# Sharing layer 0's low-part subtraction between GpSimd and VectorE, with per-engine semaphores and a revised x1 hand-off

A Trainium2 kernel in raw Bass, reviewed for correctness before it was run.

## The reference

~~~python
import numpy as np
import jax
import jax.numpy as jnp
def _softmax(x, axis=-1):
    return jax.nn.softmax(x, axis=axis)
def _gelu(x):
    return jax.nn.gelu(x, approximate=True)
def _silu(x):
    return jax.nn.silu(x)
def _sigmoid(x):
    return jax.nn.sigmoid(x)
def _layernorm(x, axis=-1, eps=1e-05):
    m = jnp.mean(x, axis=axis, keepdims=True)
    v = jnp.var(x, axis=axis, keepdims=True)
    return (x - m) / jnp.sqrt(v + eps)
def _scatter_add(tgt, idx, src, axis=0):
    return tgt.at[idx].add(src)
def _segment_sum(src, seg, n):
    return jax.ops.segment_sum(src, seg, n)
kernel_name = 'mk_dlrm_tower_d1_rec_r8_c48d35'
def setup_inputs(seed: int=0):
    np.random.seed(seed)
    _w = jnp.asarray
    def _rec_inputs():
        import jax
        import jax.numpy as jnp
        _tk = jax.random.key(seed)
        dense_ctx = jax.random.normal(jax.random.fold_in(_tk, 190), (1024, 16), jnp.float32)
        ids = jnp.stack([jax.random.randint(jax.random.fold_in(_tk, 200 + f), (1024,), 0, v, jnp.int32) for f, v in enumerate([125000, 1250, 1000, 1250, 125000, 12500, 1250, 125000, 1000, 1250, 12500, 1000, 125000, 125000, 1250, 12500, 1000, 125000, 1250, 1000, 12500, 125000, 1250, 1000, 125000, 12500, 1250, 1250, 12500, 12500, 12500, 1250, 1000, 125000, 125000, 125000, 1250, 12500, 125000])], axis=1)
        tbl_0 = 0.05 * jax.random.normal(jax.random.fold_in(_tk, 500 + 0), (125000, 16), jnp.float32)
        tbl_1 = 0.05 * jax.random.normal(jax.random.fold_in(_tk, 500 + 1), (1250, 16), jnp.float32)
        tbl_2 = 0.05 * jax.random.normal(jax.random.fold_in(_tk, 500 + 2), (1000, 16), jnp.float32)
        tbl_3 = 0.05 * jax.random.normal(jax.random.fold_in(_tk, 500 + 3), (1250, 16), jnp.float32)
        tbl_4 = 0.05 * jax.random.normal(jax.random.fold_in(_tk, 500 + 4), (125000, 16), jnp.float32)
        tbl_5 = 0.05 * jax.random.normal(jax.random.fold_in(_tk, 500 + 5), (12500, 16), jnp.float32)
        tbl_6 = 0.05 * jax.random.normal(jax.random.fold_in(_tk, 500 + 6), (1250, 16), jnp.float32)
        tbl_7 = 0.05 * jax.random.normal(jax.random.fold_in(_tk, 500 + 7), (125000, 16), jnp.float32)
        tbl_8 = 0.05 * jax.random.normal(jax.random.fold_in(_tk, 500 + 8), (1000, 16), jnp.float32)
        tbl_9 = 0.05 * jax.random.normal(jax.random.fold_in(_tk, 500 + 9), (1250, 16), jnp.float32)
        tbl_10 = 0.05 * jax.random.normal(jax.random.fold_in(_tk, 500 + 10), (12500, 16), jnp.float32)
        tbl_11 = 0.05 * jax.random.normal(jax.random.fold_in(_tk, 500 + 11), (1000, 16), jnp.float32)
        tbl_12 = 0.05 * jax.random.normal(jax.random.fold_in(_tk, 500 + 12), (125000, 16), jnp.float32)
        tbl_13 = 0.05 * jax.random.normal(jax.random.fold_in(_tk, 500 + 13), (125000, 16), jnp.float32)
        tbl_14 = 0.05 * jax.random.normal(jax.random.fold_in(_tk, 500 + 14), (1250, 16), jnp.float32)
        tbl_15 = 0.05 * jax.random.normal(jax.random.fold_in(_tk, 500 + 15), (12500, 16), jnp.float32)
        tbl_16 = 0.05 * jax.random.normal(jax.random.fold_in(_tk, 500 + 16), (1000, 16), jnp.float32)
        tbl_17 = 0.05 * jax.random.normal(jax.random.fold_in(_tk, 500 + 17), (125000, 16), jnp.float32)
        tbl_18 = 0.05 * jax.random.normal(jax.random.fold_in(_tk, 500 + 18), (1250, 16), jnp.float32)
        tbl_19 = 0.05 * jax.random.normal(jax.random.fold_in(_tk, 500 + 19), (1000, 16), jnp.float32)
        tbl_20 = 0.05 * jax.random.normal(jax.random.fold_in(_tk, 500 + 20), (12500, 16), jnp.float32)
        tbl_21 = 0.05 * jax.random.normal(jax.random.fold_in(_tk, 500 + 21), (125000, 16), jnp.float32)
        tbl_22 = 0.05 * jax.random.normal(jax.random.fold_in(_tk, 500 + 22), (1250, 16), jnp.float32)
        tbl_23 = 0.05 * jax.random.normal(jax.random.fold_in(_tk, 500 + 23), (1000, 16), jnp.float32)
        tbl_24 = 0.05 * jax.random.normal(jax.random.fold_in(_tk, 500 + 24), (125000, 16), jnp.float32)
        tbl_25 = 0.05 * jax.random.normal(jax.random.fold_in(_tk, 500 + 25), (12500, 16), jnp.float32)
        tbl_26 = 0.05 * jax.random.normal(jax.random.fold_in(_tk, 500 + 26), (1250, 16), jnp.float32)
        tbl_27 = 0.05 * jax.random.normal(jax.random.fold_in(_tk, 500 + 27), (1250, 16), jnp.float32)
        tbl_28 = 0.05 * jax.random.normal(jax.random.fold_in(_tk, 500 + 28), (12500, 16), jnp.float32)
        tbl_29 = 0.05 * jax.random.normal(jax.random.fold_in(_tk, 500 + 29), (12500, 16), jnp.float32)
        tbl_30 = 0.05 * jax.random.normal(jax.random.fold_in(_tk, 500 + 30), (12500, 16), jnp.float32)
        tbl_31 = 0.05 * jax.random.normal(jax.random.fold_in(_tk, 500 + 31), (1250, 16), jnp.float32)
        tbl_32 = 0.05 * jax.random.normal(jax.random.fold_in(_tk, 500 + 32), (1000, 16), jnp.float32)
        tbl_33 = 0.05 * jax.random.normal(jax.random.fold_in(_tk, 500 + 33), (125000, 16), jnp.float32)
        tbl_34 = 0.05 * jax.random.normal(jax.random.fold_in(_tk, 500 + 34), (125000, 16), jnp.float32)
        tbl_35 = 0.05 * jax.random.normal(jax.random.fold_in(_tk, 500 + 35), (125000, 16), jnp.float32)
        tbl_36 = 0.05 * jax.random.normal(jax.random.fold_in(_tk, 500 + 36), (1250, 16), jnp.float32)
        tbl_37 = 0.05 * jax.random.normal(jax.random.fold_in(_tk, 500 + 37), (12500, 16), jnp.float32)
        tbl_38 = 0.05 * jax.random.normal(jax.random.fold_in(_tk, 500 + 38), (125000, 16), jnp.float32)
        _rk = jax.random.fold_in(_tk, 7)
        W_top1 = 0.05 * jax.random.normal(jax.random.fold_in(_tk, 801), (400, 512), jnp.float32)
        W_top2 = 0.0441942 * jax.random.normal(jax.random.fold_in(_tk, 802), (512, 256), jnp.float32)
        W_top3 = 0.0625 * jax.random.normal(jax.random.fold_in(_tk, 803), (256, 1), jnp.float32)
        b_top1 = jnp.zeros((512,), jnp.float32)
        b_top2 = jnp.zeros((256,), jnp.float32)
        return (dense_ctx, ids, tbl_0, tbl_1, tbl_2, tbl_3, tbl_4, tbl_5, tbl_6, tbl_7, tbl_8, tbl_9, tbl_10, tbl_11, tbl_12, tbl_13, tbl_14, tbl_15, tbl_16, tbl_17, tbl_18, tbl_19, tbl_20, tbl_21, tbl_22, tbl_23, tbl_24, tbl_25, tbl_26, tbl_27, tbl_28, tbl_29, tbl_30, tbl_31, tbl_32, tbl_33, tbl_34, tbl_35, tbl_36, tbl_37, tbl_38, W_top1, b_top1, W_top2, b_top2, W_top3)
    dense_ctx, ids, tbl_0, tbl_1, tbl_2, tbl_3, tbl_4, tbl_5, tbl_6, tbl_7, tbl_8, tbl_9, tbl_10, tbl_11, tbl_12, tbl_13, tbl_14, tbl_15, tbl_16, tbl_17, tbl_18, tbl_19, tbl_20, tbl_21, tbl_22, tbl_23, tbl_24, tbl_25, tbl_26, tbl_27, tbl_28, tbl_29, tbl_30, tbl_31, tbl_32, tbl_33, tbl_34, tbl_35, tbl_36, tbl_37, tbl_38, W_top1, b_top1, W_top2, b_top2, W_top3 = _rec_inputs()
    def _L0_rec_setup():
        import jax, jax.numpy as jnp
        import numpy as np
        B, F0, D = (512, 39, 16)
        CIN = [128, 128, 128]
        def _cin_layer(X0, Xi, W, b):
            H = W.shape[0]
            F0_, Fi = (X0.shape[1], Xi.shape[1])
            Wr = W.reshape(H, F0_, Fi)
            return jnp.einsum('hjk,bjd,bkd->bhd', Wr, X0, Xi) + b[None, :, None]
        key = jax.random.key(seed)
        ks = jax.random.split(key, 4)
        x = jax.random.normal(ks[0], (B, F0, D), dtype=jnp.float32)
        fields = [F0] + CIN
        inp = {'embedded_features': x}
        for i in range(len(CIN)):
            cin = F0 * fields[i]
            cout = fields[i + 1]
            kw = jax.random.fold_in(ks[1], i)
            inp[f'W{i}'] = jax.random.normal(kw, (cout, cin), dtype=jnp.float32) / np.sqrt(cin)
            inp[f'b{i}'] = jnp.zeros((cout,), dtype=jnp.float32)
        return inp
    _L0_rec_all = _L0_rec_setup()
    _L0_rec_in = {k: v for k, v in _L0_rec_all.items() if k in ('W0', 'b0', 'W1', 'b1', 'W2', 'b2')}
    del _L0_rec_all
    return {'dense_ctx': dense_ctx, 'ids': ids, 'tbl_0': tbl_0, 'tbl_1': tbl_1, 'tbl_2': tbl_2, 'tbl_3': tbl_3, 'tbl_4': tbl_4, 'tbl_5': tbl_5, 'tbl_6': tbl_6, 'tbl_7': tbl_7, 'tbl_8': tbl_8, 'tbl_9': tbl_9, 'tbl_10': tbl_10, 'tbl_11': tbl_11, 'tbl_12': tbl_12, 'tbl_13': tbl_13, 'tbl_14': tbl_14, 'tbl_15': tbl_15, 'tbl_16': tbl_16, 'tbl_17': tbl_17, 'tbl_18': tbl_18, 'tbl_19': tbl_19, 'tbl_20': tbl_20, 'tbl_21': tbl_21, 'tbl_22': tbl_22, 'tbl_23': tbl_23, 'tbl_24': tbl_24, 'tbl_25': tbl_25, 'tbl_26': tbl_26, 'tbl_27': tbl_27, 'tbl_28': tbl_28, 'tbl_29': tbl_29, 'tbl_30': tbl_30, 'tbl_31': tbl_31, 'tbl_32': tbl_32, 'tbl_33': tbl_33, 'tbl_34': tbl_34, 'tbl_35': tbl_35, 'tbl_36': tbl_36, 'tbl_37': tbl_37, 'tbl_38': tbl_38, 'W_top1': W_top1, 'b_top1': b_top1, 'W_top2': W_top2, 'b_top2': b_top2, 'W_top3': W_top3, 'L0_rec_W0': _L0_rec_in['W0'], 'L0_rec_b0': _L0_rec_in['b0'], 'L0_rec_W1': _L0_rec_in['W1'], 'L0_rec_b1': _L0_rec_in['b1'], 'L0_rec_W2': _L0_rec_in['W2'], 'L0_rec_b2': _L0_rec_in['b2']}
def reference(dense_ctx, ids, tbl_0, tbl_1, tbl_2, tbl_3, tbl_4, tbl_5, tbl_6, tbl_7, tbl_8, tbl_9, tbl_10, tbl_11, tbl_12, tbl_13, tbl_14, tbl_15, tbl_16, tbl_17, tbl_18, tbl_19, tbl_20, tbl_21, tbl_22, tbl_23, tbl_24, tbl_25, tbl_26, tbl_27, tbl_28, tbl_29, tbl_30, tbl_31, tbl_32, tbl_33, tbl_34, tbl_35, tbl_36, tbl_37, tbl_38, W_top1, b_top1, W_top2, b_top2, W_top3, L0_rec_W0, L0_rec_b0, L0_rec_W1, L0_rec_b1, L0_rec_W2, L0_rec_b2):
    import jax
    import jax.numpy as jnp
    def _L0_rec_ref(embedded_features, W0, b0, W1, b1, W2, b2):
        import jax, jax.numpy as jnp
        import numpy as np
        B, F0, D = (512, 39, 16)
        CIN = [128, 128, 128]
        def _cin_layer(X0, Xi, W, b):
            H = W.shape[0]
            F0_, Fi = (X0.shape[1], Xi.shape[1])
            Wr = W.reshape(H, F0_, Fi)
            return jnp.einsum('hjk,bjd,bkd->bhd', Wr, X0, Xi) + b[None, :, None]
        X0 = embedded_features
        Ws = [(W0, b0), (W1, b1), (W2, b2)]
        Xi = X0
        res = []
        for W, b in Ws:
            Xi = _cin_layer(X0, Xi, W, b)
            res.append(Xi.sum(axis=2))
        return jnp.concatenate(res, axis=1)
    e = jnp.stack([tbl_0[ids[:, 0]], tbl_1[ids[:, 1]], tbl_2[ids[:, 2]], tbl_3[ids[:, 3]], tbl_4[ids[:, 4]], tbl_5[ids[:, 5]], tbl_6[ids[:, 6]], tbl_7[ids[:, 7]], tbl_8[ids[:, 8]], tbl_9[ids[:, 9]], tbl_10[ids[:, 10]], tbl_11[ids[:, 11]], tbl_12[ids[:, 12]], tbl_13[ids[:, 13]], tbl_14[ids[:, 14]], tbl_15[ids[:, 15]], tbl_16[ids[:, 16]], tbl_17[ids[:, 17]], tbl_18[ids[:, 18]], tbl_19[ids[:, 19]], tbl_20[ids[:, 20]], tbl_21[ids[:, 21]], tbl_22[ids[:, 22]], tbl_23[ids[:, 23]], tbl_24[ids[:, 24]], tbl_25[ids[:, 25]], tbl_26[ids[:, 26]], tbl_27[ids[:, 27]], tbl_28[ids[:, 28]], tbl_29[ids[:, 29]], tbl_30[ids[:, 30]], tbl_31[ids[:, 31]], tbl_32[ids[:, 32]], tbl_33[ids[:, 33]], tbl_34[ids[:, 34]], tbl_35[ids[:, 35]], tbl_36[ids[:, 36]], tbl_37[ids[:, 37]], tbl_38[ids[:, 38]]], axis=1)
    z = _L0_rec_ref(e, L0_rec_W0, L0_rec_b0, L0_rec_W1, L0_rec_b1, L0_rec_W2, L0_rec_b2)
    z = z.reshape(z.shape[0], -1)
    h = jnp.concatenate([z, dense_ctx], axis=1)
    h = jnp.maximum(h @ W_top1 + b_top1, 0.0)
    h = jnp.maximum(h @ W_top2 + b_top2, 0.0)
    y = h @ W_top3
    return y
_drawn_inputs = setup_inputs
def setup_inputs(seed=0):
    import zlib
    import numpy as np
    out = dict(_drawn_inputs(seed))
    spreads = {'b_top1': (0.0, 0.1),
     'b_top2': (0.0, 0.1),
     'L0_rec_b0': (0.0, 0.1),
     'L0_rec_b1': (0.0, 0.1),
     'L0_rec_b2': (0.0, 0.1)}
    factors = {'tbl_0': 8.0,
     'tbl_1': 5.805,
     'tbl_2': 4.934,
     'tbl_3': 7.056,
     'tbl_4': 8.0,
     'tbl_5': 8.0,
     'tbl_6': 8.0,
     'tbl_7': 6.799,
     'tbl_8': 8.0,
     'tbl_9': 8.0,
     'tbl_10': 8.0,
     'tbl_11': 6.719,
     'tbl_12': 8.0,
     'tbl_13': 8.0,
     'tbl_14': 4.221,
     'tbl_15': 5.35,
     'tbl_16': 8.0,
     'tbl_17': 8.0,
     'tbl_18': 8.0,
     'tbl_19': 5.767,
     'tbl_20': 7.303,
     'tbl_21': 8.0,
     'tbl_22': 8.0,
     'tbl_23': 8.0,
     'tbl_24': 8.0,
     'tbl_25': 7.191,
     'tbl_26': 5.788,
     'tbl_27': 8.0,
     'tbl_28': 8.0,
     'tbl_29': 8.0,
     'tbl_30': 6.374,
     'tbl_31': 6.127,
     'tbl_32': 8.0,
     'tbl_33': 6.992,
     'tbl_34': 8.0,
     'tbl_35': 7.558,
     'tbl_36': 8.0,
     'tbl_37': 6.434,
     'tbl_38': 8.0,
     'L0_rec_W0': 3.122}
    for name, (base, spread) in spreads.items():
        noise = np.random.default_rng([zlib.crc32(name.encode()), seed]).standard_normal(out[name].shape)
        drawn = base * np.exp(spread * noise) if base else spread * noise
        out[name] = jnp.asarray(drawn.astype(out[name].dtype))
    for name, factor in factors.items():
        out[name] = (out[name] * factor).astype(out[name].dtype)
    return out
~~~

## The kernel before

This version passed the check below.

~~~python
from contextlib import ExitStack
import concourse.bass as bass
from concourse import mybir
F32 = mybir.dt.float32
F32R = mybir.dt.float32r
I32 = mybir.dt.int32
ALU = mybir.AluOpType
ACT = mybir.ActivationFunctionType
AX = mybir.AxisListType
P = 128
B, F, D, H = 1024, 39, 16, 128
N_CIN = 3
DENSE = 16
TOP1, TOP2 = 512, 256
BLOCK_ROWS = 128
BLOCKS = B // BLOCK_ROWS
BLOCK_COLS = BLOCK_ROWS * D
CHUNKS = 4
CHUNK = BLOCK_COLS // CHUNKS
TILES = BLOCK_COLS // P
TPC = TILES // CHUNKS
TILE_ROWS = P // D
COPIES = 3
PAIRS = COPIES * F
UNITS = -(-(F // 2 + 1) // COPIES)
LO = 64
SPLIT = LO + F
JB = 4
BANKS = -(-F // JB)
T_RING = 4
JOIN_AT = (2, 3)
J1 = F + 1
JPAD = 40
ACT_BANKS = (0, 2, 4, 7)
FIELDS_OF = [min(JB, F - JB * q) for q in range(BANKS)]
DVE_BANKS = tuple(q for q in range(BANKS) if q not in ACT_BANKS)
DVE_UNITS = sum(FIELDS_OF[q] for q in DVE_BANKS)
GP_STEPS = len(ACT_BANKS)
DIAG_RING = 2 * TPC
ETR = 4
L2_FROM, L2_SLOTS, L2_EACH = 11, 13, 3
SLOTS = TILES * BANKS
CHUNK_SLOTS = TPC * BANKS
STEP = 3
SELECT_AT, Z_AT, Z_HI_AT, Z_LO_AT, SUM_AT = 2, 4, 7, 8, 12
COPIES_AT, X0_TURN_AT, X0_T_AT, X1_HI_AT, X1_LO_AT = 1, 3, 5, 33, 34
TURN_AT = [2 * CHUNK_SLOTS + x for x in (25, 28, 31, 34)]
GATHER_FROM, GATHER_STEP = 3 * CHUNK_SLOTS + 1, 3
GATHERS_FIRST = -(-(SLOTS - GATHER_FROM) // GATHER_STEP)
def dve_units_before(q):
    return sum(FIELDS_OF[x] for x in DVE_BANKS if x < q)
def act_banks_before(q):
    return sum(1 for x in ACT_BANKS if x < q)
def cin_tower(nc, ids, dense_t, w0_fwd, w0_rev, w1, w2, b0, b1_rows, b2, select, ident, mask,
              w_top1, w_top1_dense, b_top1, w_top2, b_top2, w_top3, out, tables):
    with ExitStack() as ctx:
        def sb(name, shape, dt=F32):
            return ctx.enter_context(nc.sbuf_tensor(name, shape, dt))
        def bank(name):
            return ctx.enter_context(nc.psum_tensor(name, [P, 512], F32))
        def sem(name):
            return ctx.enter_context(nc.semaphore(name))
        w1_hi = sb("w1_hi", [P, F * H], F32R)
        w1_lo = sb("w1_lo", [P, F * H], F32R)
        w2_sb = sb("w2_sb", [P, F, H])
        w0_hi = sb("w0_hi", [PAIRS, UNITS, H], F32R)
        w0_lo = sb("w0_lo", [PAIRS, UNITS, H], F32R)
        sel = sb("sel", [SPLIT, UNITS + 1, PAIRS], F32R)
        ident_sb = sb("ident_sb", [P, P])
        b0_sb = sb("b0_sb", [P, 1])
        b1_sb = sb("b1_sb", [P, H])
        b2_sb = sb("b2_sb", [P, 1])
        b0_d = sb("b0_d", [P, 1])
        b2_d = sb("b2_d", [P, 1])
        wt1 = sb("wt1", [P, N_CIN, TOP1])
        wt1_dense = sb("wt1_dense", [DENSE, TOP1])
        wt2 = sb("wt2", [P, TOP1 // P, TOP2])
        wt3 = sb("wt3", [P, TOP2 // P])
        bt1 = sb("bt1", [P, TOP1 // P])
        bt2 = sb("bt2", [P, TOP2 // P])
        ids_cur = sb("ids_cur", [P, F], I32)
        emb = sb("emb", [P, F * D])
        x0 = sb("x0", [SPLIT, BLOCK_COLS], F32R)
        x0_copies = sb("x0_copies", [PAIRS, CHUNK])
        x0_t = sb("x0_t", [P, TILES, JPAD])
        z = sb("z", [PAIRS, 2, CHUNK])
        z_hi = sb("z_hi", [PAIRS, 2, CHUNK], F32R)
        z_lo = sb("z_lo", [PAIRS, 2, CHUNK], F32R)
        x1_hi = sb("x1_hi", [P, BLOCK_COLS], F32R)
        x1_lo = sb("x1_lo", [P, BLOCK_COLS], F32R)
        prod = sb("prod", [P, 2, len(ACT_BANKS), JB * H])
        gp_sum = sb("gp_sum", [P, 2, 2, H])
        dve_sum = sb("dve_sum", [P, 2, 2, H])
        x2 = sb("x2", [P, 4, H])
        x0_diag = sb("x0_diag", [P, DIAG_RING, TILE_ROWS, JPAD])
        y_sb = sb("y_sb", [P, JPAD, BLOCK_ROWS])
        feat = sb("feat", [P, N_CIN, B])
        dense = sb("dense", [DENSE, B])
        y_out = sb("y_out", [1, B])
        w2_flat = w2_sb[:, :, :].rearrange("p j h -> p (j h)")
        h1 = w2_flat[:, 0:4 * 512].rearrange("p (m n) -> p m n", m=TOP1 // P)
        h2 = w2_flat[:, 4 * 512:6 * 512].rearrange("p (m n) -> p m n", m=TOP2 // P)
        w1_raw = y_sb[:, 0:F, :].rearrange("p j h -> p (j h)")
        raw = prod[:, :, :, :].rearrange("p a b c -> p (a b c)")
        n_w0 = UNITS * H
        w0_fwd_raw = raw[0:PAIRS, 0:n_w0]
        w0_rev_raw = raw[0:PAIRS, n_w0:2 * n_w0]
        sel_raw = raw[0:SPLIT, 2 * n_w0:2 * n_w0 + (UNITS + 1) * PAIRS]
        ps_t = [bank(f"ps_t{i}") for i in range(T_RING)]
        ps_sel = [bank(f"ps_sel{i}") for i in range(2)]
        ps_x1 = bank("ps_x1")
        ps_y = bank("ps_y")
        consts_in = sem("consts_in")
        mask_in = sem("mask_in")
        w0_in = sem("w0_in")
        w1_in = sem("w1_in")
        w2_in = sem("w2_in")
        top_in = sem("top_in")
        ids_in = sem("ids_in")
        emb_in = sem("emb_in")
        out_done = sem("out_done")
        zeroed = sem("zeroed")
        w0_folded = sem("w0_folded")
        w0_split = sem("w0_split")
        sel_cast = sem("sel_cast")
        w1_hi_set = sem("w1_hi_set")
        w1_split = sem("w1_split")
        bias_scaled = sem("bias_scaled")
        emb_turned = sem("emb_turned")
        x0_hi_set = sem("x0_hi_set")
        x0_lo_set = sem("x0_lo_set")
        copies_selected = sem("copies_selected")
        copies_set = sem("copies_set")
        x0_turned = sem("x0_turned")
        x0_t_set = sem("x0_t_set")
        shift_selected = sem("shift_selected")
        z_set = sem("z_set")
        z_hi_set = sem("z_hi_set")
        z_lo_set = sem("z_lo_set")
        z_used = sem("z_used")
        x1_hi_set = sem("x1_hi_set")
        x1_done = sem("x1_done")
        bank_done = sem("bank_done")
        dve_steps = sem("dve_steps")
        act_scaled = sem("act_scaled")
        gp_steps = sem("gp_steps")
        joined = sem("joined")
        diag_in = [sem(f"diag_in{i}") for i in range(2)]
        y_done = sem("y_done")
        y_set = sem("y_set")
        l2_done = sem("l2_done")
        l1_feat_set = sem("l1_feat_set")
        l2_feat_set = sem("l2_feat_set")
        feat0_done = sem("feat0_done")
        top_mm = sem("top_mm")
        top_act = sem("top_act")
        block = ctx.enter_context(nc.Block())
        def position(s, q):
            return s * BANKS + q
        def layer0_at(p):
            c = p // CHUNK_SLOTS + 1
            return c // CHUNKS, c % CHUNKS, p % CHUNK_SLOTS
        @block.sync
        def _(sp):
            sp.dma_start(ids_cur[:, :], ids[0]).then_inc(ids_in, 16)
            sp.dma_start(ident_sb[:, :], ident).then_inc(consts_in, 16)
            for i in range(DIAG_RING):
                sp.dma_start(x0_diag[:, i], mask).then_inc(mask_in, 16)
            sp.dma_start(b0_sb[:, :], b0).then_inc(consts_in, 16)
            sp.dma_start(b1_sb[:, :], b1_rows).then_inc(consts_in, 16)
            sp.dma_start(b2_sb[:, :], b2).then_inc(consts_in, 16)
            sp.dma_start(sel_raw, select).then_inc(w0_in, 16)
            sp.dma_start(w0_fwd_raw, w0_fwd).then_inc(w0_in, 16)
            sp.dma_start(w0_rev_raw, w0_rev).then_inc(w0_in, 16)
            sp.dma_start(w1_raw, w1).then_inc(w1_in, 16)
            sp.dma_start(w2_sb[:, :, :], w2).then_inc(w2_in, 16)
            for t, d in ((wt1[:, :, :], w_top1), (wt1_dense[:, :], w_top1_dense), (bt1[:, :], b_top1),
                         (wt2[:, :, :], w_top2), (bt2[:, :], b_top2), (wt3[:, :], w_top3),
                         (dense[:, :], dense_t)):
                sp.dma_start(t, d).then_inc(top_in, 16)
            def next_ids(k):
                sp.wait_ge(emb_in, 16 * F * k)
                src = ids[k] if isinstance(k, int) else ids[bass.ds(k, 1)].rearrange("a p f -> (a p) f")
                sp.dma_start(ids_cur[:, :], src).then_inc(ids_in, 16)
            def diagonal(k, c):
                chunk = CHUNKS * k + c
                sp.wait_ge(x0_t_set, chunk + 1)
                sp.nop(nofuse=True)
                if not (isinstance(chunk, int) and chunk < 2):
                    sp.wait_ge(y_done, TPC * (chunk - 1))
                for r in range(TILE_ROWS):
                    rows = slice(D * r, D * r + D)
                    sp.dma_start(x0_diag[rows, TPC * (c % 2):TPC * (c % 2 + 1), r, 0:F],
                                 x0_t[rows, TPC * c:TPC * (c + 1), 0:F]).then_inc(diag_in[c % 2], 16)
            next_ids(1)
            sp.wait_ge(mask_in, 16 * DIAG_RING)
            diagonal(0, 0)
            for c in range(1, CHUNKS):
                diagonal(0, c)
            next_ids(2)
            diagonal(1, 0)
            with sp.Fori(1, BLOCKS - 2) as k:
                for c in range(1, CHUNKS):
                    diagonal(k, c)
                next_ids(k + 2)
                diagonal(k + 1, 0)
            for c in range(1, CHUNKS):
                diagonal(BLOCKS - 2, c)
            for c in range(CHUNKS):
                diagonal(BLOCKS - 1, c)
            sp.wait_ge(top_act, 2 * 7)
            sp.dma_start(out.rearrange("b a -> a b"), y_out[:, :]).then_inc(out_done, 16)
            sp.wait_ge(out_done, 16)
        @block.gpsimd
        def _(gp):
            def gather(f):
                gp.indirect_dma_start(emb[:, D * f:D * f + D], None, tables[f],
                                      bass.IndirectOffsetOnAxis(ap=ids_cur[:, f:f + 1], axis=0)).then_inc(emb_in, 16)
            def layer0(k, c, u):
                t, r = divmod(u - Z_LO_AT, STEP)
                if r == 0 and 0 <= t < UNITS:
                    n = (k * CHUNKS + c) * UNITS + t
                    b = (c * UNITS + t) % 2
                    gp.wait_ge(z_hi_set, n + 1)
                    if not (isinstance(n, int) and n < 2):
                        gp.wait_ge(z_used, n - 1)
                    gp.tensor_tensor(z_lo[:, b, :], z[:, b, :], z_hi[:, b, :].bitcast(F32),
                                     ALU.subtract).then_inc(z_lo_set, 1)
            def block_of(k, first, prepares, gathers):
                for p in range(SLOTS):
                    s, q = divmod(p, BANKS)
                    g = TILES * k + s
                    pair = prod[:, s % 2]
                    if q - 1 in ACT_BANKS[1:]:
                        n = ACT_BANKS.index(q - 1)
                        gp.wait_ge(act_scaled, len(ACT_BANKS) * g + n + 1)
                        if n >= 2:
                            gp.wait_ge(gp_steps, GP_STEPS * g + n - 1)
                        gp.tensor_tensor(pair[:, 0, :], pair[:, 0, :], pair[:, n, :], ALU.add).then_inc(gp_steps, 1)
                        if n == len(ACT_BANKS) - 1:
                            gp.wait_ge(gp_steps, GP_STEPS * g + n)
                            if s >= 2 or not first:
                                gp.wait_ge(joined, 2 * (g - 1))
                            gp.tensor_tensor(gp_sum[:, s % 2].rearrange("p a h -> p (a h)"), pair[:, 0, 0:2 * H],
                                             pair[:, 0, 2 * H:4 * H], ALU.add).then_inc(gp_steps, 1)
                    ahead, c, u = layer0_at(p)
                    if ahead == 0 or prepares:
                        layer0(k + ahead, c, u)
                    f, r = divmod(p - GATHER_FROM, GATHER_STEP)
                    if gathers and r == 0 and f >= 0:
                        if f == 0:
                            gp.wait_ge(emb_turned, ETR * (k + 2))
                            gp.wait_ge(ids_in, 16 * (k + 3))
                            gp.nop(nofuse=True)
                        gather(f)
                    f, r = divmod(p, GATHER_STEP)
                    if prepares and r == 0 and f + GATHERS_FIRST < F:
                        if f == 0:
                            gp.nop(nofuse=True)
                        gather(f + GATHERS_FIRST)
            gp.memset(x0[:, :].bitcast(F32), 0.0).then_inc(zeroed, 1)
            gp.wait_ge(ids_in, 16)
            for f in range(F):
                gather(f)
            for u in range(CHUNK_SLOTS):
                layer0(0, 0, u)
            gp.wait_ge(emb_turned, ETR)
            gp.wait_ge(ids_in, 16 * 2)
            for f in range(GATHERS_FIRST):
                gather(f)
            block_of(0, True, True, True)
            with gp.Fori(1, BLOCKS - 2) as k:
                block_of(k, False, True, True)
            block_of(BLOCKS - 2, False, True, False)
            block_of(BLOCKS - 1, False, False, False)
        @block.scalar
        def _(act):
            def turned(k, r):
                ps = ps_sel[r % 2]
                act.wait_ge(emb_turned, ETR * k + r + 1)
                if r == 0 and not (isinstance(k, int) and k == 0):
                    act.wait_ge(shift_selected, UNITS * CHUNKS * k)
                act.activation(
                    x0[0:F, :].rearrange("p (b d) -> p d b", d=D)[:, 4 * r:4 * r + 4, :],
                    ps[0:F, :].rearrange("p (d b) -> p d b", d=4), ACT.Copy).then_inc(x0_hi_set, 1)
            def layer0(k, c, u):
                chunk = CHUNKS * k + c
                cols = slice(c * CHUNK, (c + 1) * CHUNK)
                known = isinstance(chunk, int)
                if u == COPIES_AT:
                    act.wait_ge(copies_selected, chunk + 1)
                    if not (known and chunk == 0):
                        act.wait_ge(z_set, UNITS * chunk)
                        act.wait_ge(x0_turned, chunk)
                    act.activation(x0_copies[:, :], ps_sel[0][0:PAIRS, :], ACT.Copy).then_inc(copies_set, 1)
                if u == X0_T_AT:
                    act.wait_ge(x0_turned, chunk + 1)
                    if not (known and chunk < CHUNKS):
                        act.wait_ge(dve_steps, DVE_UNITS * TPC * (chunk - CHUNKS + 1))
                        act.wait_ge(diag_in[c % 2], 16 * TILE_ROWS * (2 * k + c // 2 - 1))
                    act.activation(
                        x0_t[:, TPC * c:TPC * (c + 1), 0:F],
                        ps_x1[:, 0:TPC * JPAD].rearrange("p (t j) -> p t j", t=TPC)[:, :, 0:F],
                        ACT.Copy).then_inc(x0_t_set, 1)
                t, r = divmod(u - Z_HI_AT, STEP)
                if r == 0 and 0 <= t < UNITS:
                    n = UNITS * chunk + t
                    b = (c * UNITS + t) % 2
                    act.wait_ge(z_set, n + 1)
                    if not (known and n < 2):
                        act.wait_ge(z_used, n - 1)
                        act.wait_ge(z_lo_set, n - 1)
                    act.activation(z_hi[:, b, :], z[:, b, :], ACT.Copy).then_inc(z_hi_set, 1)
                if u == X1_HI_AT:
                    act.wait_ge(z_used, UNITS * (chunk + 1))
                    if not (known and chunk < CHUNKS):
                        act.wait_ge(bank_done, BANKS * TPC * (chunk - CHUNKS + 1))
                    act.activation(x1_hi[:, cols], ps_x1[:, :], ACT.Identity,
                                   bias=b0_sb[:, 0:1]).then_inc(x1_hi_set, 1)
            def store_y(k, s):
                act.wait_ge(y_done, TILES * k + s + 1)
                act.activation(y_sb[:, :, TILE_ROWS * s:TILE_ROWS * (s + 1)],
                               ps_y[:, 0:TILE_ROWS * JPAD].rearrange("p (b j) -> p j b", j=JPAD),
                               ACT.Copy).then_inc(y_set, 1)
            def cin_features(k):
                act.wait_ge(l2_done, k + 1)
                act.activation(feat[:, 1, bass.ds(BLOCK_ROWS * k, BLOCK_ROWS)], y_sb[:, F, :],
                               ACT.Copy).then_inc(l1_feat_set, 1)
                act.activation(feat[:, 2, bass.ds(BLOCK_ROWS * k, BLOCK_ROWS)], ps_y[:, 0:BLOCK_ROWS],
                               ACT.Identity, bias=b2_d[:, 0:1]).then_inc(l2_feat_set, 1)
            def block_of(k, first, prepares):
                for p in range(SLOTS):
                    s, q = divmod(p, BANKS)
                    g = TILES * k + s
                    if q in ACT_BANKS:
                        n = ACT_BANKS.index(q)
                        act.wait_ge(bank_done, BANKS * g + q + 1)
                        if n == 0 and (s >= 2 or not first):
                            act.wait_ge(gp_steps, GP_STEPS * (g - 1))
                        for x in range(JB):
                            j = JB * q + x
                            ins = act.activation(prod[:, s % 2, n, H * x:H * (x + 1)],
                                                 ps_t[(BANKS * s + q) % T_RING][:, H * x:H * (x + 1)],
                                                 ACT.Copy, scale=x0_t[:, s, j:j + 1])
                        ins.then_inc(act_scaled, 1)
                    if p == position(0, 9) and not first:
                        store_y(k - 1, TILES - 1)
                    if p == position(2, 4) and not first:
                        cin_features(k - 1)
                    if p == position(2, 6):
                        if not first:
                            act.wait_ge(l1_feat_set, k)
                        store_y(k, 0)
                    if p == position(3, 0):
                        store_y(k, 1)
                    if q == 9 and s >= 3:
                        store_y(k, s - 1)
                    ahead, c, u = layer0_at(p)
                    if ahead == 0 or prepares:
                        layer0(k + ahead, c, u)
                    if prepares and p - 2 in TURN_AT:
                        turned(k + 1, TURN_AT.index(p - 2))
            act.wait_ge(w0_in, 16 * 3)
            act.activation(sel[:, :, :].rearrange("p t m -> p (t m)"), sel_raw, ACT.Copy).then_inc(sel_cast, 1)
            act.wait_ge(w0_folded, 1)
            act.activation(w0_hi[:, :, :].rearrange("p t h -> p (t h)"), w0_fwd_raw, ACT.Copy).then_inc(w0_split, 1)
            act.wait_ge(consts_in, 16 * 4)
            act.activation(b0_d[:, :], b0_sb[:, :], ACT.Copy, scale=float(D)).then_inc(bias_scaled, 1)
            act.activation(b2_d[:, :], b2_sb[:, :], ACT.Copy, scale=float(D)).then_inc(bias_scaled, 1)
            act.wait_ge(w1_in, 16)
            act.activation(w1_hi[:, :], w1_raw, ACT.Copy).then_inc(w1_hi_set, 1)
            act.wait_ge(bias_scaled, 2)
            act.wait_ge(zeroed, 1)
            for r in range(ETR):
                turned(0, r)
            for u in range(CHUNK_SLOTS):
                layer0(0, 0, u)
            act.wait_ge(w1_split, 1)
            act.wait_ge(w0_split, 2)
            block_of(0, True, True)
            with act.Fori(1, BLOCKS - 1) as k:
                block_of(k, False, True)
            block_of(BLOCKS - 1, False, False)
            store_y(BLOCKS - 1, TILES - 1)
            cin_features(BLOCKS - 1)
            for half in range(2):
                for m in range(TOP1 // P):
                    act.wait_ge(top_mm, 7 * half + m + 1)
                    if m == 0 and half == 1:
                        act.wait_ge(top_mm, 6)
                    act.activation(h1[:, m, :], ps_t[m][:, :], ACT.Relu, bias=bt1[:, m:m + 1]).then_inc(top_act, 1)
                for m in range(TOP2 // P):
                    act.wait_ge(top_mm, 7 * half + 5 + m)
                    act.activation(h2[:, m, :], (ps_sel[0], ps_x1)[m][:, :], ACT.Relu,
                                   bias=bt2[:, m:m + 1]).then_inc(top_act, 1)
                act.wait_ge(top_mm, 7 * half + 7)
                act.activation(y_out[:, 512 * half:512 * half + 512], ps_y[0:1, :], ACT.Copy).then_inc(top_act, 1)
        @block.vector
        def _(dve):
            def turned(k, r):
                ps = ps_sel[r % 2]
                dve.wait_ge(x0_hi_set, ETR * k + r + 1)
                dve.tensor_tensor(
                    x0[LO:SPLIT, :].rearrange("p (b d) -> p d b", d=D)[:, 4 * r:4 * r + 4, :],
                    ps[0:F, :].rearrange("p (d b) -> p d b", d=4),
                    x0[0:F, :].bitcast(F32).rearrange("p (b d) -> p d b", d=D)[:, 4 * r:4 * r + 4, :],
                    ALU.subtract).then_inc(x0_lo_set, 1)
            def layer0(k, c, u):
                chunk = CHUNKS * k + c
                cols = slice(c * CHUNK, (c + 1) * CHUNK)
                known = isinstance(chunk, int)
                t, r = divmod(u - Z_AT, STEP)
                if r == 0 and 0 <= t < UNITS:
                    n = UNITS * chunk + t
                    b = (c * UNITS + t) % 2
                    if t == 0:
                        dve.wait_ge(copies_set, chunk + 1)
                    dve.wait_ge(shift_selected, n + 1)
                    if not (known and n < 2):
                        dve.wait_ge(z_lo_set, n - 1)
                    dve.tensor_tensor(z[:, b, :], ps_sel[(t + 1) % 2][0:PAIRS, :], x0_copies[:, :],
                                      ALU.mult).then_inc(z_set, 1)
                if u == X1_LO_AT:
                    dve.wait_ge(x1_hi_set, chunk + 1)
                    dve.scalar_tensor_tensor(x1_lo[:, cols], ps_x1[:, :], b0_sb[:, 0:1], x1_hi[:, cols].bitcast(F32),
                                             ALU.add, ALU.subtract).then_inc(x1_done, 1)
                    dve.tensor_reduce(feat[:, 0, bass.ds(BLOCK_ROWS * k + CHUNK // D * c, CHUNK // D)],
                                      ps_x1[:, :].rearrange("p (b d) -> p b d", d=D), AX.X,
                                      ALU.add).then_inc(x1_done, 1)
            def join(k, s, step, early):
                g = TILES * k + s
                mine = dve_sum[:, s % 2].rearrange("p a h -> p (a h)")
                if step == 0:
                    dve.wait_ge(gp_steps, GP_STEPS * (g + 1))
                    dve.wait_ge(dve_steps, DVE_UNITS * (g + 1))
                    dve.tensor_tensor(mine, mine, gp_sum[:, s % 2].rearrange("p a h -> p (a h)"),
                                      ALU.add).then_inc(joined, 1)
                else:
                    dve.wait_ge(joined, 2 * g + 1)
                    if not early:
                        dve.wait_ge(y_done, g - 3)
                    dve.tensor_tensor(x2[:, s % 4, :], dve_sum[:, s % 2, 0, :], dve_sum[:, s % 2, 1, :],
                                      ALU.add).then_inc(joined, 1)
            def block_of(k, first, prepares):
                for p in range(SLOTS):
                    s, q = divmod(p, BANKS)
                    g = TILES * k + s
                    if q in DVE_BANKS:
                        dve.wait_ge(bank_done, BANKS * g + q + 1)
                        if q == 0 and s % TPC == 0:
                            dve.wait_ge(x0_t_set, CHUNKS * k + s // TPC + 1)
                        for x in range(FIELDS_OF[q]):
                            n = dve_units_before(q) + x
                            j = JB * q + x
                            mine = dve_sum[:, s % 2, n % 2, :]
                            t_j = ps_t[(BANKS * s + q) % T_RING][:, H * x:H * (x + 1)]
                            if n >= 2:
                                dve.wait_ge(dve_steps, DVE_UNITS * g + n - 1)
                            elif n == 0 and (s >= 2 or not first):
                                dve.wait_ge(joined, 2 * (g - 1))
                            if n == 1:
                                dve.tensor_scalar(mine, t_j, x0_t[:, s, j:j + 1], None, ALU.mult).then_inc(dve_steps, 1)
                            else:
                                dve.scalar_tensor_tensor(mine, t_j, x0_t[:, s, j:j + 1], b1_sb[:, :] if n == 0 else mine,
                                                         ALU.mult, ALU.add).then_inc(dve_steps, 1)
                    if q in JOIN_AT and s > 0:
                        join(k, s - 1, JOIN_AT.index(q), first and s - 1 < 4)
                    if q in JOIN_AT and s == 0 and not first:
                        join(k - 1, TILES - 1, JOIN_AT.index(q), False)
                    ahead, c, u = layer0_at(p)
                    if ahead == 0 or prepares:
                        layer0(k + ahead, c, u)
                    if prepares and p - 3 in TURN_AT:
                        turned(k + 1, TURN_AT.index(p - 3))
            dve.wait_ge(w0_in, 16 * 3)
            dve.tensor_tensor(w0_fwd_raw, w0_fwd_raw, w0_rev_raw, ALU.add).then_inc(w0_folded, 1)
            dve.wait_ge(w0_split, 1)
            dve.tensor_tensor(w0_lo[:, :, :].rearrange("p t h -> p (t h)"), w0_fwd_raw,
                              w0_hi[:, :, :].rearrange("p t h -> p (t h)").bitcast(F32),
                              ALU.subtract).then_inc(w0_split, 1)
            dve.wait_ge(w1_hi_set, 1)
            dve.tensor_tensor(w1_lo[:, :], w1_raw, w1_hi[:, :].bitcast(F32), ALU.subtract).then_inc(w1_split, 1)
            dve.wait_ge(consts_in, 16 * 4)
            for r in range(ETR):
                turned(0, r)
            for u in range(CHUNK_SLOTS):
                layer0(0, 0, u)
            block_of(0, True, True)
            with dve.Fori(1, BLOCKS - 1) as k:
                block_of(k, False, True)
            block_of(BLOCKS - 1, False, False)
            join(BLOCKS - 1, TILES - 1, 0, False)
            join(BLOCKS - 1, TILES - 1, 1, False)
            dve.wait_ge(x1_done, 2 * CHUNKS * BLOCKS)
            dve.wait_ge(bias_scaled, 2)
            dve.tensor_scalar(feat[:, 0, :], feat[:, 0, :], b0_d[:, 0:1], None, ALU.add).then_inc(feat0_done, 1)
        @block.tensor
        def _(pe):
            def turn(k, r):
                ps = ps_sel[r % 2]
                known = isinstance(k, int)
                if r == 0:
                    pe.wait_ge(emb_in, 16 * F * (k + 1))
                if r < 2 and not (known and k == 0):
                    pe.wait_ge(z_set, UNITS * CHUNKS * k - 1 + r)
                if r >= 2:
                    pe.wait_ge(x0_lo_set, ETR * k + r - 1)
                pe.nop(nofuse=True)
                for x in range(4):
                    ins = pe.transpose(ps[0:F, BLOCK_ROWS * x:BLOCK_ROWS * (x + 1)],
                                       emb[:, :].rearrange("p (j d) -> p d j", d=D)[:, 4 * r + x, :],
                                       ident_sb[:, :])
                ins.then_inc(emb_turned, 1)
            def layer0(k, c, u):
                chunk = CHUNKS * k + c
                known = isinstance(chunk, int)
                cols = slice(c * CHUNK, (c + 1) * CHUNK)
                if u == 0:
                    pe.wait_ge(x0_lo_set, ETR * (k + 1))
                    if not (known and chunk == 0):
                        pe.wait_ge(z_set, UNITS * chunk - 1)
                    pe.matmul(ps_sel[0][0:PAIRS, :], sel[:, UNITS, :], x0[:, cols], start=True,
                              stop=True).then_inc(copies_selected, 1)
                if u == X0_TURN_AT:
                    pe.wait_ge(copies_set, chunk + 1)
                    if not (known and chunk == 0):
                        pe.wait_ge(x1_done, 2 * chunk)
                    pe.nop(nofuse=True)
                    for t in range(TPC):
                        ins = pe.transpose(ps_x1[:, JPAD * t:JPAD * t + F], x0_copies[0:F, P * t:P * (t + 1)],
                                           ident_sb[0:F, 0:F])
                    ins.then_inc(x0_turned, 1)
                t, r = divmod(u - SELECT_AT, STEP)
                if r == 0 and 0 <= t < UNITS:
                    n = UNITS * chunk + t
                    if t == 1:
                        pe.wait_ge(copies_set, chunk + 1)
                    elif not (known and n == 0):
                        pe.wait_ge(z_set, n - (t > 0))
                    pe.matmul(ps_sel[(t + 1) % 2][0:PAIRS, :], sel[:, t, :], x0[:, cols], start=True,
                              stop=True).then_inc(shift_selected, 1)
                t, r = divmod(u - SUM_AT, STEP)
                if r == 0 and 0 <= t < UNITS:
                    n = UNITS * chunk + t
                    b = (c * UNITS + t) % 2
                    if t == 0:
                        pe.wait_ge(x0_t_set, chunk + 1)
                    pe.wait_ge(z_lo_set, n + 1)
                    pe.matmul(ps_x1[:, :], w0_hi[:, t, :], z_hi[:, b, :], start=(t == 0), stop=False)
                    pe.matmul(ps_x1[:, :], w0_lo[:, t, :], z_hi[:, b, :], start=False, stop=False)
                    pe.matmul(ps_x1[:, :], w0_hi[:, t, :], z_lo[:, b, :], start=False,
                              stop=(t == UNITS - 1)).then_inc(z_used, 1)
            def sum_over_d(k, s):
                g = TILES * k + s
                c = s // TPC
                pe.wait_ge(joined, 2 * (g + 1))
                pe.wait_ge(diag_in[c % 2], 16 * TILE_ROWS * (2 * k + c // 2 + 1))
                if s > 0:
                    pe.wait_ge(y_set, g)
                elif not (isinstance(k, int) and k == 0):
                    pe.wait_ge(l2_feat_set, k)
                pe.matmul(ps_y[:, 0:TILE_ROWS * JPAD], x2[:, s % 4, :],
                          x0_diag[:, s % DIAG_RING].rearrange("p b j -> p (b j)"), start=True, stop=True).then_inc(y_done, 1)
            def layer2(k, j):
                if j == 0:
                    pe.wait_ge(y_set, TILES * (k + 1))
                ins = pe.matmul(ps_y[:, 0:BLOCK_ROWS], w2_sb[:, j, :], y_sb[:, j, :], start=(j == 0), stop=(j == F - 1))
                if j == F - 1:
                    ins.then_inc(l2_done, 1)
            def block_of(k, first, prepares):
                for p in range(SLOTS):
                    s, q = divmod(p, BANKS)
                    g = TILES * k + s
                    if not (first and p < T_RING):
                        so, qo = divmod(p - T_RING, BANKS)
                        go = TILES * k + so
                        if qo in ACT_BANKS:
                            pe.wait_ge(act_scaled, len(ACT_BANKS) * go + act_banks_before(qo) + 1)
                        else:
                            pe.wait_ge(dve_steps, DVE_UNITS * go + dve_units_before(qo + 1))
                    if q == 0 and s % TPC == 0:
                        pe.wait_ge(x1_done, 2 * (CHUNKS * k + s // TPC + 1))
                    w = FIELDS_OF[q] * H
                    ps = ps_t[p % T_RING][:, 0:w]
                    cols = slice(P * s, P * (s + 1))
                    js = slice(JB * H * q, JB * H * q + w)
                    pe.matmul(ps, x1_hi[:, cols], w1_hi[:, js], start=True, stop=False)
                    pe.matmul(ps, x1_hi[:, cols], w1_lo[:, js], start=False, stop=False)
                    pe.matmul(ps, x1_lo[:, cols], w1_hi[:, js], start=False, stop=True).then_inc(bank_done, 1)
                    if p == position(0, 8) and not first:
                        sum_over_d(k - 1, TILES - 1)
                    if not first and L2_FROM <= p < L2_FROM + L2_SLOTS:
                        for j in range(L2_EACH * (p - L2_FROM), min(F, L2_EACH * (p - L2_FROM + 1))):
                            layer2(k - 1, j)
                    if p == position(2, 5):
                        sum_over_d(k, 0)
                    if p == position(2, 9):
                        sum_over_d(k, 1)
                    if q == 8 and s >= 3:
                        sum_over_d(k, s - 1)
                    ahead, c, u = layer0_at(p)
                    if ahead == 0 or prepares:
                        layer0(k + ahead, c, u)
                    if prepares and p in TURN_AT:
                        turn(k + 1, TURN_AT.index(p))
            pe.wait_ge(consts_in, 16 * 4)
            for r in range(ETR):
                turn(0, r)
            pe.wait_ge(sel_cast, 1)
            pe.wait_ge(w0_split, 2)
            for u in range(CHUNK_SLOTS):
                layer0(0, 0, u)
            pe.wait_ge(w1_split, 1)
            block_of(0, True, True)
            pe.wait_ge(w2_in, 16)
            with pe.Fori(1, BLOCKS - 1) as k:
                block_of(k, False, True)
            block_of(BLOCKS - 1, False, False)
            sum_over_d(BLOCKS - 1, TILES - 1)
            for j in range(F):
                layer2(BLOCKS - 1, j)
            pe.wait_ge(top_in, 16 * 7)
            pe.wait_ge(feat0_done, 1)
            pe.wait_ge(l2_feat_set, BLOCKS)
            for half in range(2):
                rows = slice(512 * half, 512 * half + 512)
                for m in range(TOP1 // P):
                    if half == 0:
                        pe.wait_ge(dve_steps, DVE_UNITS * TILES * BLOCKS)
                        pe.wait_ge(act_scaled, len(ACT_BANKS) * TILES * BLOCKS)
                    else:
                        pe.wait_ge(top_act, m + 1)
                    for n in range(N_CIN):
                        pe.matmul(ps_t[m][:, :], wt1[:, n, P * m:P * (m + 1)], feat[:, n, rows], start=(n == 0), stop=False)
                    pe.matmul(ps_t[m][:, :], wt1_dense[:, P * m:P * (m + 1)], dense[:, rows], start=False,
                              stop=True).then_inc(top_mm, 1)
                for m in range(TOP2 // P):
                    pe.wait_ge(top_act, 7 * half + TOP1 // P)
                    for n in range(TOP1 // P):
                        ins = pe.matmul((ps_sel[0], ps_x1)[m][:, :], wt2[:, n, P * m:P * (m + 1)], h1[:, n, :],
                                        start=(n == 0), stop=(n == TOP1 // P - 1))
                    ins.then_inc(top_mm, 1)
                pe.wait_ge(top_act, 7 * half + 6)
                for n in range(TOP2 // P):
                    ins = pe.matmul(ps_y[0:1, :], wt3[:, n:n + 1], h2[:, n, :], start=(n == 0), stop=(n == TOP2 // P - 1))
                ins.then_inc(top_mm, 1)
def _pair_layout(w, reverse):
    import numpy as np
    o = np.zeros((COPIES, F, UNITS, H), w.dtype)
    j = np.arange(F)
    for t in range(UNITS):
        for g in range(COPIES):
            s = COPIES * t + g
            if s > F // 2 or (reverse and s == 0):
                continue
            k = (j + s) % F
            o[g, :, t, :] = (w[:, k, j] if reverse else w[:, j, k]).T
    return o.reshape(PAIRS, UNITS * H)
def _select_layout():
    import numpy as np
    o = np.zeros((SPLIT, UNITS + 1, COPIES, F), np.float32)
    for t in range(UNITS + 1):
        for g in range(COPIES):
            s = 0 if t == UNITS else COPIES * t + g
            for j in range(F):
                o[(j + s) % F, t, g, j] = 1.0
                o[LO + (j + s) % F, t, g, j] = 1.0
    return o.reshape(SPLIT, (UNITS + 1) * PAIRS)
def kernel(**inputs):
    import numpy as np
    import concourse.bacc as _bacc
    from concourse import mybir as _mybir
    from concourse.bass_utils import run_bass_kernel_spmd as _run
    a = {n: np.asarray(v) for n, v in inputs.items()}
    mask = np.zeros((P, TILE_ROWS, JPAD), np.float32)
    for p in range(P):
        mask[p, p // D, F] = 1.0
    arrays = {
        "ids": a["ids"].reshape(BLOCKS, BLOCK_ROWS, F),
        "dense_t": a["dense_ctx"].T,
        "w0_fwd": _pair_layout(a["L0_rec_W0"].reshape(H, F, F), False),
        "w0_rev": _pair_layout(a["L0_rec_W0"].reshape(H, F, F), True),
        "w1": a["L0_rec_W1"].reshape(H, F, H).transpose(2, 1, 0).reshape(H, F * H),
        "w2": a["L0_rec_W2"].reshape(H, F, H).transpose(2, 1, 0),
        "b0": a["L0_rec_b0"].reshape(H, 1),
        "b1_rows": np.broadcast_to(a["L0_rec_b1"], (P, H)),
        "b2": a["L0_rec_b2"].reshape(H, 1),
        "select": _select_layout(),
        "ident": np.eye(P, dtype=np.float32),
        "mask": mask,
        "w_top1": a["W_top1"][:N_CIN * H].reshape(N_CIN, H, TOP1).transpose(1, 0, 2),
        "w_top1_dense": a["W_top1"][N_CIN * H:],
        "b_top1": a["b_top1"].reshape(TOP1 // P, P).T,
        "w_top2": a["W_top2"].reshape(TOP1 // P, P, TOP2).transpose(1, 0, 2),
        "b_top2": a["b_top2"].reshape(TOP2 // P, P).T,
        "w_top3": a["W_top3"].reshape(TOP2 // P, P).T,
    }
    for f in range(F):
        arrays[f"tbl_{f}"] = a[f"tbl_{f}"]
    nc = _bacc.Bacc("TRN2", target_bir_lowering=False, num_devices=1)
    args, maps = {}, {}
    for n, v in arrays.items():
        v = np.ascontiguousarray(v)
        maps[f"in_{n}"] = v
        args[n] = nc.dram_tensor(f"in_{n}", v.shape, _mybir.dt.from_np(v.dtype), kind="ExternalInput").ap()
    tables = [args.pop(f"tbl_{f}") for f in range(F)]
    out = nc.dram_tensor("out_0", (B, 1), _mybir.dt.float32, kind="ExternalOutput").ap()
    cin_tower(nc, **args, out=out, tables=tables)
    return _run(nc, [maps], core_ids=[0]).results[0]["out_0"]
~~~

## The change

Layer 0 splits each pair product `z` into a float32r high part and a low part. The low-part subtraction was all on GpSimd; now units 1, 3 and 5 of each chunk go to VectorE and units 0, 2, 4 and 6 stay on GpSimd, so PE waits less for the slower engine. Each engine gets its own counting semaphore, and `low_part_count` and `two_before` turn a unit index into the right semaphore and count. PE also starts a chunk's layer-1 matmuls once `x1_lo` is written, without waiting for the feature reduction that follows it.

~~~diff
--- before.py
+++ after.py
@@ -35,8 +35,9 @@
 FIELDS_OF = [min(JB, F - JB * q) for q in range(BANKS)]
 DVE_BANKS = tuple(q for q in range(BANKS) if q not in ACT_BANKS)
 DVE_UNITS = sum(FIELDS_OF[q] for q in DVE_BANKS)
 GP_STEPS = len(ACT_BANKS)
+DVE_LOW = tuple(range(1, UNITS, 2))
 DIAG_RING = 2 * TPC
 ETR = 4
 L2_FROM, L2_SLOTS, L2_EACH = 11, 13, 3
 SLOTS = TILES * BANKS
@@ -48,8 +49,10 @@
 GATHER_FROM, GATHER_STEP = 3 * CHUNK_SLOTS + 1, 3
 GATHERS_FIRST = -(-(SLOTS - GATHER_FROM) // GATHER_STEP)
 def dve_units_before(q):
     return sum(FIELDS_OF[x] for x in DVE_BANKS if x < q)
+def low_part_count(chunk, t):
+    return (UNITS // 2 if t in DVE_LOW else UNITS - UNITS // 2) * chunk + t // 2 + 1
 def act_banks_before(q):
     return sum(1 for x in ACT_BANKS if x < q)
 def cin_tower(nc, ids, dense_t, w0_fwd, w0_rev, w1, w2, b0, b1_rows, b2, select, ident, mask,
               w_top1, w_top1_dense, b_top1, w_top2, b_top2, w_top3, out, tables):
@@ -135,9 +138,10 @@
         x0_t_set = sem("x0_t_set")
         shift_selected = sem("shift_selected")
         z_set = sem("z_set")
         z_hi_set = sem("z_hi_set")
-        z_lo_set = sem("z_lo_set")
+        z_lo_gp = sem("z_lo_gp")
+        z_lo_dve = sem("z_lo_dve")
         z_used = sem("z_used")
         x1_hi_set = sem("x1_hi_set")
         x1_done = sem("x1_done")
         bank_done = sem("bank_done")
@@ -154,8 +158,12 @@
         feat0_done = sem("feat0_done")
         top_mm = sem("top_mm")
         top_act = sem("top_act")
         block = ctx.enter_context(nc.Block())
+        def z_lo_set(t):
+            return z_lo_dve if t in DVE_LOW else z_lo_gp
+        def two_before(chunk, t):
+            return (chunk, t - 2) if t >= 2 else (chunk - 1, t - 2 + UNITS)
         def position(s, q):
             return s * BANKS + q
         def layer0_at(p):
             c = p // CHUNK_SLOTS + 1
@@ -217,16 +225,16 @@
                 gp.indirect_dma_start(emb[:, D * f:D * f + D], None, tables[f],
                                       bass.IndirectOffsetOnAxis(ap=ids_cur[:, f:f + 1], axis=0)).then_inc(emb_in, 16)
             def layer0(k, c, u):
                 t, r = divmod(u - Z_LO_AT, STEP)
-                if r == 0 and 0 <= t < UNITS:
+                if r == 0 and 0 <= t < UNITS and t not in DVE_LOW:
                     n = (k * CHUNKS + c) * UNITS + t
                     b = (c * UNITS + t) % 2
                     gp.wait_ge(z_hi_set, n + 1)
                     if not (isinstance(n, int) and n < 2):
                         gp.wait_ge(z_used, n - 1)
                     gp.tensor_tensor(z_lo[:, b, :], z[:, b, :], z_hi[:, b, :].bitcast(F32),
-                                     ALU.subtract).then_inc(z_lo_set, 1)
+                                     ALU.subtract).then_inc(z_lo_gp, 1)
             def block_of(k, first, prepares, gathers):
                 for p in range(SLOTS):
                     s, q = divmod(p, BANKS)
                     g = TILES * k + s
@@ -308,9 +316,10 @@
                     b = (c * UNITS + t) % 2
                     act.wait_ge(z_set, n + 1)
                     if not (known and n < 2):
                         act.wait_ge(z_used, n - 1)
-                        act.wait_ge(z_lo_set, n - 1)
+                        was, tw = two_before(chunk, t)
+                        act.wait_ge(z_lo_set(tw), low_part_count(was, tw))
                     act.activation(z_hi[:, b, :], z[:, b, :], ACT.Copy).then_inc(z_hi_set, 1)
                 if u == X1_HI_AT:
                     act.wait_ge(z_used, UNITS * (chunk + 1))
                     if not (known and chunk < CHUNKS):
@@ -416,11 +425,21 @@
                     if t == 0:
                         dve.wait_ge(copies_set, chunk + 1)
                     dve.wait_ge(shift_selected, n + 1)
                     if not (known and n < 2):
-                        dve.wait_ge(z_lo_set, n - 1)
+                        was, tw = two_before(chunk, t)
+                        dve.wait_ge(z_lo_set(tw), low_part_count(was, tw))
                     dve.tensor_tensor(z[:, b, :], ps_sel[(t + 1) % 2][0:PAIRS, :], x0_copies[:, :],
                                       ALU.mult).then_inc(z_set, 1)
+                t, r = divmod(u - Z_LO_AT, STEP)
+                if r == 0 and t in DVE_LOW:
+                    n = UNITS * chunk + t
+                    b = (c * UNITS + t) % 2
+                    dve.wait_ge(z_hi_set, n + 1)
+                    if not (known and n < 2):
+                        dve.wait_ge(z_used, n - 1)
+                    dve.tensor_tensor(z_lo[:, b, :], z[:, b, :], z_hi[:, b, :].bitcast(F32),
+                                      ALU.subtract).then_inc(z_lo_dve, 1)
                 if u == X1_LO_AT:
                     dve.wait_ge(x1_hi_set, chunk + 1)
                     dve.scalar_tensor_tensor(x1_lo[:, cols], ps_x1[:, :], b0_sb[:, 0:1], x1_hi[:, cols].bitcast(F32),
                                              ALU.add, ALU.subtract).then_inc(x1_done, 1)
@@ -544,9 +563,9 @@
                     n = UNITS * chunk + t
                     b = (c * UNITS + t) % 2
                     if t == 0:
                         pe.wait_ge(x0_t_set, chunk + 1)
-                    pe.wait_ge(z_lo_set, n + 1)
+                    pe.wait_ge(z_lo_set(t), low_part_count(chunk, t))
                     pe.matmul(ps_x1[:, :], w0_hi[:, t, :], z_hi[:, b, :], start=(t == 0), stop=False)
                     pe.matmul(ps_x1[:, :], w0_lo[:, t, :], z_hi[:, b, :], start=False, stop=False)
                     pe.matmul(ps_x1[:, :], w0_hi[:, t, :], z_lo[:, b, :], start=False,
                               stop=(t == UNITS - 1)).then_inc(z_used, 1)
@@ -578,9 +597,9 @@
                             pe.wait_ge(act_scaled, len(ACT_BANKS) * go + act_banks_before(qo) + 1)
                         else:
                             pe.wait_ge(dve_steps, DVE_UNITS * go + dve_units_before(qo + 1))
                     if q == 0 and s % TPC == 0:
-                        pe.wait_ge(x1_done, 2 * (CHUNKS * k + s // TPC + 1))
+                        pe.wait_ge(x1_done, 2 * (CHUNKS * k + s // TPC) + 1)
                     w = FIELDS_OF[q] * H
                     ps = ps_t[p % T_RING][:, 0:w]
                     cols = slice(P * s, P * (s + 1))
                     js = slice(JB * H * q, JB * H * q + w)
~~~

## The check

The check is the build for the chip, then a run in the instruction-level simulator with its race detector on. The run must end, and the outputs must be finite and agree with the reference within bounds. The ways it can end:

A. it passes
B. a data race: two accesses to the same memory (SBUF, PSUM or DRAM) that nothing orders, a PSUM bank conflict among them
C. a semaphore race: a wait that different increments can meet, or an increment or clear that is not ordered with a wait and can change what the wait sees
D. deadlock or hang: instructions wait on each other for ever, whether the build finds the cycle, the simulator stops, or the run times out
E. NaN or inf turns up in an output or on the way
F. wrong values: finite, but they differ from the reference by more than the check allows
G. a read of memory that was never written or still holds another tile's data, or an access out of bounds
H. the build refuses the kernel: no space, an operand or instruction that the hardware rules do not allow, or a check of the builder such as low-precision accumulation
I. the chip stops the program with an error

## The review, before the run

Constants: `UNITS` = 7, `DVE_LOW` = (1, 3, 5), `CHUNK_SLOTS` = 40, 32 chunks in all.

**The weakened `x1_done` wait (deserves the least trust).** VectorE increments `x1_done` twice per chunk: first the `scalar_tensor_tensor` that writes `x1_lo`, then the `tensor_reduce` that reads `ps_x1`. PE now waits for `2 * (CHUNKS * k + s // TPC) + 1`, so the reduce may still be reading `ps_x1`.
- The layer-1 matmuls write only `ps_t`. They read `x1_lo`, ordered by this wait, and `x1_hi`, ordered because VectorE waited on `x1_hi_set` first.
- The next writer of `ps_x1` is the transpose group at u = 3, which has its own `pe.wait_ge(x1_done, 2 * chunk)` and then a `nop(nofuse=True)`. In that slot range `chunk` is the current chunk plus one, so the count covers the reduce.
- ScalarE's next read of that bank waits on `x0_turned`, which comes after those transposes.
- After the last chunk `ps_x1` is reused by the top MLP. PE waits for `feat0_done` there, and VectorE reaches that only after `x1_done` = 64. The same chain orders the reduce's write to `feat`.
- An odd count is not ambiguous, since both increments come from VectorE's in-order queue. PE's `dve_steps` waits already stop between two steps that may both be in flight.

**Counts.** GpSimd makes 4 increments per chunk and VectorE 3. `low_part_count` gives 4c+1..4c+4 for t = 0, 2, 4, 6 and 3c+1..3c+3 for t = 1, 3, 5. `two_before` sends t = 0 to (c−1, 5), which is 3c on `z_lo_dve`, and t = 1 to (c−1, 6), which is 4c on `z_lo_gp`. In the first symbolic trip (k = 1, chunk 5, t = 0) the wait is 15, and five chunks give 15. The first two units skip the waits by `known and n < 2`. Each new semaphore has one incrementing engine.

**Buffers.** 28 units per block is even, so the parity `b` matches n % 2 in every block.
- `z[b]`: VectorE overwrites it after the low part of n−2. That subtraction waited on `z_hi_set`, so ScalarE's read is finished too.
- `z_hi[b]`: ScalarE waits for `z_used` ≥ n−1 and for the low part of n−2, which covers both readers.
- `z_lo[b]`: whichever engine writes, it waits for `z_used` ≥ n−1. At a chunk boundary VectorE's t = 5 is followed in the same buffer by GpSimd's t = 0, and PE's use lies between them.
- VectorE reads its own earlier `z`. The order comes through ScalarE: `z_set`, then `z_hi_set`, then VectorE's wait.
- PE reads `z_hi` without a direct wait, but both low-part writers waited for `z_hi_set`.
- No GpSimd result was ordered only by the old semaphore: `gp_steps`, `emb_in` and `zeroed` are waited on explicitly.

**Deadlock.** The new VectorE work sits at u = 8+3t (11, 17, 23). It waits for ScalarE at u = 7+3t and for PE at u = 6+3t, both earlier slots. PE consumes at u = 12+3t. VectorE's `z` for t = 3 waits at u = 13 on its own increment from u = 11. PE's ring reuse waits reach back four slots. ScalarE's slot-9 `store_y` needs PE slot 8, which needs the VectorE join at slot 3. No edge points to a later slot, and the prologue keeps the same order.

**Build and operands.** A VectorE subtract into float32r with a `bitcast(F32)` input is already used for `w0_lo`. Both SBUF inputs start at partition 0, so they share a quadrant. The symbolic arithmetic uses forms already present, such as `UNITS * chunk` and `chunk - CHUNKS + 1`. No reference to the old semaphore remains, and one semaphore is added.

**Numerics.** The formula is unchanged and only the executing engine differs. GpSimd and VectorE skip complementary units, so every `z_lo` unit is written once.

Chances: A 93%, B 2%, C 1.5%, D 1.5%, E 0.2%, F 0.8%, G 0.3%, H 0.5%, I 0.2%.

Forecast: A.

## The result

The version passed the check.

## Why

Layer 0 has `UNITS` = 7 units per chunk. VectorE now takes low parts 1, 3 and 5, and GpSimd keeps 0, 2, 4 and 6. The pass agrees with the following reading.

**One counter per engine.** Each of `z_lo_gp` and `z_lo_dve` is raised by a single engine, in its own program order. `low_part_count` gives 4c+1 to 4c+4 for GpSimd and 3c+1 to 3c+3 for VectorE in chunk c.
- At chunk 5, unit 0, `two_before` returns (4, 5). The wait is 3·4 + 2 + 1 = 15, which is exactly what five chunks of VectorE increments give.
- Had both engines raised one counter, PE's wait of 2 for unit 1 of chunk 0 could have been met by units 0 and 2. Unit 2 needs `z_used` ≥ 1 and its own `z_hi_set`, but not the low part of unit 1. PE could then have read `z_lo` for unit 1 before VectorE wrote it (not run).
- Had the factors 3 and 4 been exchanged, the VectorE product of unit 3 in chunk 1, at u = 13, would wait for 5. VectorE's own low part of unit 3, at u = 17, is what would raise the count from 4 to 5. The waiter stands before the holder on the same engine, so VectorE would stop there (not run).

**Buffers shared by two writers.** `z_lo[:, b, :]` is now written by both engines, and at a chunk boundary VectorE's unit 5 is followed in the same buffer by GpSimd's unit 0. Both engines keep `wait_ge(z_used, n - 1)`. PE raised that count only after reading the earlier contents, and it read them only after `pe.wait_ge(z_lo_set(t), low_part_count(chunk, t))`. ScalarE's `z_hi` of the same unit also waits for `z_used` ≥ n−1, and both engines wait for its `z_hi_set`, so the same order also comes through ScalarE. With both paths gone a new low part could overwrite one that PE still reads (not run).

**`z` and `z_hi`.** VectorE rewrites `z` after the low part of unit n−2. That subtraction had waited for `z_hi_set`, so ScalarE's read is over too. PE reads `z_hi` with no wait of its own, but each low part it waits for came after the matching `z_hi_set`.

**The earlier release of layer 1.** PE now waits for `2 * (CHUNKS * k + s // TPC) + 1`, which counts the write of `x1_lo` but not the reduction that reads `ps_x1`. PE's layer-1 matmuls write only `ps_t`, so they do not touch the bank being reduced.
- PE next writes `ps_x1` in the transposes at u = 3, where `chunk` is one higher. `pe.wait_ge(x1_done, 2 * chunk)` there requires both increments of the chunk just used.
- After chunk 31 the next writer is the top MLP, behind `feat0_done`. VectorE raises that after waiting for `x1_done` = 64.
- Weakening the wait at the transposes as well would have left a PE write and a VectorE read of one bank unordered at chunk 1, whose transposes come before PE's first ring wait (not run). In later chunks PE's ring waits on `dve_steps` count steps that stand behind that reduction in VectorE's queue.

**Progress.** The new VectorE work at u = 8+3t needs ScalarE at u = 7+3t and PE at u = 6+3t (for unit 1, PE at u = 30 of the chunk before), all earlier slots. PE consumes the result at u = 12+3t.

Only the whole change was run. The evidence does not separate its two halves, does not show which waits are redundant, and says nothing about speed.

## On a chip

The pass leaves open whether the split is faster on a chip. The Trainium skill, page "SBUF — State Buffer", says a VectorE instruction with two SBUF inputs contends with a GpSimd instruction that reads SBUF, and the two engines' subtractions are of that kind, so they may block each other. No chip run is shown, so the float32r rounding of the low part on VectorE against GpSimd is also untested there.

## The review in hindsight

The forecast was right. The deciding step was to treat the weakened `x1_done` wait as the least trusted place and look for the next writer of `ps_x1`, rather than stop at the matmuls directly behind the wait. It found the transposes' `pe.wait_ge(x1_done, 2 * chunk)`, noted that `chunk` is one ahead there, and then closed the last chunk through `feat0_done`.

The counts were worked with numbers across a chunk boundary and into the first symbolic trip. The shared `z_lo` buffer was followed through the change of writer from unit 5 to unit 0. The odd-count step rests on VectorE's increments arriving in queue order, for which the review cites the `dve_steps` waits of the version that had passed. Its PE slot u = 6+3t holds for units 3 and 5; unit 1 needs PE at u = 30 of the chunk before, which is earlier still, so the conclusion stands. The review states that each new semaphore has one incrementing engine, but does not work out what a single shared counter would have allowed.

## What to carry to other kernels

When work behind one counting semaphore is divided between two engines, and a wait for part of the count could be met by increments other than the ones it needs, give each engine its own counter, as here, and recompute every wait, including those that reach back across a chunk or loop boundary. For each buffer that now has two writers, check that the later writer waits for the consumer of the earlier contents.

When a wait is lowered to release an engine sooner, list what the dropped increment covered. Then find the next writer of the memory it read and the readers of what it wrote, and check that each is behind a wait that covers the full count, on the first and last trips too.
